# A change to a kernel

A Trainium2 kernel in Tile for eight cores. Each change is traced through the code before it is run; then its result is given, and at the end why.

## The inputs

From the reference program:

~~~python
kernel_name = 'mk_xattn_ffn_d1_seqx_r4_c04711'
~~~

The reference program's inputs, by name, type and shape, before any split over the cores:

~~~text
x: bfloat16 [4, 512, 256]
ctx_1024: bfloat16 [4, 512, 256]
L0_xattn_Wq: bfloat16 [256, 256]
L0_xattn_bq: bfloat16 [256]
L0_xattn_Wk: bfloat16 [256, 256]
L0_xattn_bk: bfloat16 [256]
L0_xattn_Wv: bfloat16 [256, 256]
L0_xattn_bv: bfloat16 [256]
L0_xattn_Wo: bfloat16 [256, 256]
L0_xattn_bo: bfloat16 [256]
L0_ffn_w1: bfloat16 [1024, 256]
L0_ffn_b1: bfloat16 [1024]
L0_ffn_w2: bfloat16 [256, 1024]
L0_ffn_b2: bfloat16 [256]
~~~

## The kernel

This version passes the check below.

~~~python
import numpy as np
import concourse.bass as bass
import concourse.tile as tile
from concourse import mybir
from concourse.libnrt import (
    PhysicalAddress,
    get_dma_mask_from_physical,
    logical_to_physical_core_id,
)
from concourse.kernels.custom_comms.operand import DstId, remote_transfer
BF = mybir.dt.bfloat16
FP16 = mybir.dt.float16
F32 = mybir.dt.float32
ALU = mybir.AluOpType
ACT = mybir.ActivationFunctionType
AX = mybir.AxisListType
ENG = mybir.EngineType
ALL8 = ("core_a", "core_b", "hbm")
L = 512
MAGIC = 1536.0
def input_shard_spec():
    batch = (("core_a", "core_b"), None, None)
    return {
        "x": batch,
        "ctx_1024": batch,
        "L0_xattn_Wq": ("hbm", None),
        "L0_xattn_bq": ("hbm",),
        "L0_xattn_Wk": ("hbm", None),
        "L0_xattn_bk": ("hbm",),
        "L0_xattn_Wv": ("hbm", None),
        "L0_xattn_bv": ("hbm",),
        "L0_ffn_w1": (ALL8, None),
        "L0_ffn_w2": (None, ALL8),
    }
def _tables():
    p = np.arange(128)
    m = np.arange(128)
    fwd = np.zeros((128, 2, 2, 2, 128))
    for tt in range(2):
        t = (2 * p + tt)[:, None]
        for par in range(2):
            ang = 2 * np.pi * (((2 * m + par)[None, :] * t) % L) / L
            fwd[:, tt, par, 0] = np.cos(ang)
            fwd[:, tt, par, 1] = np.sin(ang)
        fwd[:, tt, 0, 1, 0] = (-1.0) ** t[:, 0]
    fwd /= 16.0
    inv = np.zeros((128, 2, 3, 256))
    tau = np.arange(256)[None, :]
    for par in range(2):
        ang = 2 * np.pi * (((2 * m + par)[:, None] * tau) % L) / L
        inv[:, 0, par] = 2 * np.cos(ang)
        inv[:, 1, par] = 2 * np.sin(ang)
    inv[0, 0, 0] = 1.0
    inv[0, 1, 0] = (-1.0) ** tau[0]
    inv[:, :, 2] = -inv[:, :, 1]
    ident = np.eye(128)
    head = (p[:, None] // 16 == np.arange(8)[None, :]).astype(float)
    ind = np.zeros((128, 4, 32))
    ind[:, 0] = np.concatenate([head, head, head, head], 1)
    ind[:, 1] = np.concatenate([head, -head, head, -head], 1)
    ind[:, 2:4] = -ind[:, 0:2]
    dm = np.zeros((128, 16))
    for h in range(8):
        dm[h, h] = dm[8 + h, h] = 0.5
        dm[h, 8 + h] = 0.5
        dm[8 + h, 8 + h] = -0.5
    row = np.zeros((128, 128))
    row[0, 0] = L / 16.0
    f16 = np.float16
    sel = np.zeros((128, 128))
    for h in range(8):
        sel[h, h::8] = 1.0
    e0 = np.zeros((128, 128))
    e0[0] = 1.0
    cst = np.concatenate([ident, np.zeros((128, 128)), ind.reshape(128, 128), dm, row, sel, e0], 1).astype(f16)
    cst[:, 128:256] = (np.eye(128).astype(np.uint16) * 0x3F80).view(f16)
    return fwd.reshape(128, 1024).astype(f16), inv.reshape(128, 1536).astype(f16), cst
def kernel(tc, ins, outs):
    nc = tc.nc
    with (
        tc.sbuf_pool(name="sb", bufs=1) as sb,
        tc.psum_pool(name="psA", bufs=2) as psA,
        tc.psum_pool(name="psB", bufs=3) as psB,
        tc.psum_pool(name="psC", bufs=2) as psC,
        tc.psum_pool(name="psF", bufs=1) as psF,
        tc.manual_schedule(engines={ENG.PE, ENG.DVE, ENG.Activation, ENG.Pool}),
    ):
        _body(tc, nc, ins, outs, sb, psA, psB, psC, psF)
def _body(tc, nc, ins, outs, sb, psA, psB, psC, psF):
    out = outs[0]
    fwd_np, inv_np, cst_np = _tables()
    fwd_d = nc.inline_tensor(fwd_np, name="dft_fwd")
    inv_d = nc.inline_tensor(inv_np, name="dft_inv")
    cst_d = nc.inline_tensor(cst_np, name="consts")
    NC = cst_np.shape[1]
    x_d, ctx_d = ins["x"], ins["ctx_1024"]
    V, S, G, T = nc.vector, nc.scalar, nc.gpsimd, nc.tensor
    def row(ap):
        return ap.unsqueeze(0)
    def t(shape, dt, name):
        return sb.tile(shape, dt, name=name)
    def pa(shape, dt, name):
        return psA.tile(shape, dt, name=name, tag="A")
    def pb(shape, dt, name):
        return psB.tile(shape, dt, name=name, tag="B")
    def pcc(shape, dt, name):
        return psC.tile(shape, dt, name=name, tag="C")
    x_sb = t([128, 4, 256], BF, "x_sb")
    c_sb = t([128, 4, 256], BF, "c_sb")
    fwd = t([128, 2, 2, 2, 128], FP16, "fwd")
    inv = t([128, 2, 3, 256], FP16, "inv")
    cst = t([128, NC], FP16, "cst")
    wkq = t([128, 2, 256], BF, "wkq")
    wv = t([128, 256], BF, "wv")
    wo = t([128, 2, 256], BF, "wo")
    w12 = t([128, 2, 256], BF, "w12")
    bqk = t([128, 3, 128], BF, "bqk")
    b2 = t([128, 256], BF, "b2")
    bo = t([128, 256], BF, "bo")
    b1 = t([128, 1024], BF, "b1")
    xo = t([128, 2, 256], BF, "xo")
    def half(ap, h):
        return ap[0, h * 256 : (h + 1) * 256, :].rearrange("(p t) d -> p (t d)", t=2)
    def hv(tl, h):
        return tl[:, 2 * h : 2 * h + 2, :].rearrange("p t d -> p (t d)")
    dma = nc.sync.dma_start
    dma(hv(x_sb, 0), half(x_d, 0))
    dma(hv(x_sb, 1), half(x_d, 1))
    dma(
        c_sb[:].rearrange("p (h t) d -> p h (t d)", h=2),
        ctx_d[0, :, :].rearrange("(h p t) d -> p h (t d)", h=2, t=2),
    )
    dma(fwd[:].rearrange("p a b c d -> p (a b c d)"), fwd_d[:, :])
    dma(w12[:, 0], ins["L0_ffn_w1"][:, :])
    dma(w12[:, 1].rearrange("p (t f) -> p t f", t=2), ins["L0_ffn_w2"][:, :].rearrange("(t p) f -> p t f", p=128))
    dma(cst[:], cst_d[:, :])
    dma(wkq[:, 0], ins["L0_xattn_Wk"][:, :])
    dma(wkq[:, 1], ins["L0_xattn_Wq"][:, :])
    dma(wv[:], ins["L0_xattn_Wv"][:, :].rearrange("(h k) d -> k h d", k=16))
    dma(wo[:], ins["L0_xattn_Wo"][:, :].rearrange("(t p) c -> p t c", p=128))
    dma(bqk[:, 1, :], row(ins["L0_xattn_bk"][:]).broadcast_to([128, 128]))
    dma(bqk[:, 0, :], row(ins["L0_xattn_bq"][:]).broadcast_to([128, 128]))
    dma(bqk[:, 2, :], row(ins["L0_xattn_bv"][:]).broadcast_to([128, 128]))
    dma(inv[:].rearrange("p a b c -> p (a b c)"), inv_d[:, :])
    pid = nc.sync.partition_id()
    dma(xo[:], x_d[0, bass.ds((pid % 2) * 256, 256), :].rearrange("(t p) d -> p t d", p=128))
    dma(bo[:], row(ins["L0_xattn_bo"][:]).broadcast_to([128, 256]))
    dma(b1[:], row(ins["L0_ffn_b1"][:]).broadcast_to([128, 1024]))
    id16 = cst[:, 0:128]
    ident = cst[:, 128:256].bitcast(BF)
    ind = cst[:, 256:384].rearrange("p (a b) -> p a b", a=4)
    dmask = cst[0:16, 384:400]
    dc0 = cst[:, 400:528]
    sel = cst[0:16, 528:656]
    ones0 = cst[:, 656:784]
    zf = t([128, 512], BF, "zf")
    V.memset(zf[:], 0.0)
    eps = t([128, 1], F32, "eps")
    V.memset(eps[:], 1e-5)
    warm = t([128, 1], F32, "warm")
    S.preload_act_table_set("natural_log_exp_and_others")
    ones_f = t([128, 128], F32, "ones_f")
    G.memset(ones_f[:], 1.0 / (1024 * 256))
    mcol = t([128, 1], BF, "mcol")
    G.memset(mcol[:], -1.0 / 256)
    self_ = t([16, 128], F32, "self")
    mhalf = t([128, 1], F32, "mhalf")
    G.memset(mhalf[:], -0.5)
    half_ = t([128, 1], F32, "half")
    G.memset(half_[:], 0.5)
    pf = psF.tile([128, 512], F32, name="pf")
    def fill(n, cols=512):
        for _ in range(n):
            T.matmul(pf[:, 0:cols], lhsT=zf[:, 0:128], rhs=zf[:, 0:cols], start=True, stop=True)
    absall = t([128, 8, 2], F32, "absall")
    wall = [t([128, 8, 256], BF, f"wall{k}") for k in range(2)]
    oall = t([128, 2, 2, 128], FP16, "oall")
    yall = t([128, 2, 8, 256], BF, "yall")
    cm = tc.collective(
        replica_groups=[list(range(8))],
        shared_outs=[absall[:], wall[0][:], wall[1][:], oall[:], yall[:]],
        sems=12,
    )
    cc = cm.__enter__()
    s_abs, l_own, *rest = cc.sems
    s_w, s_pair, s_y = rest[0:2], rest[2:4], (rest[4:7], rest[7:10])
    groups = (((1, 2, 3), (4, 5), (6, 7)), ((1,), (2, 3, 4, 5), (6, 7)))
    st = t([128, 4, 6], F32, "st")
    mv = t([128, 4, 2], F32, "mv")
    lnv = t([128, 4], F32, "lnv")
    rstd = t([128, 4], F32, "rstd")
    V.bn_stats(st[:, 0, :], x_sb[:, 0, :])
    V.bn_stats(st[:, 1, :], x_sb[:, 1, :])
    V.bn_aggr(mv[:, 0, :], st[:, 0, :])
    V.bn_aggr(mv[:, 1, :], st[:, 1, :])
    V.bn_stats(st[:, 2, :], x_sb[:, 2, :])
    V.bn_stats(st[:, 3, :], x_sb[:, 3, :])
    V.bn_aggr(mv[:, 2, :], st[:, 2, :])
    V.bn_aggr(mv[:, 3, :], st[:, 3, :])
    for hh in range(2):
        r = slice(2 * hh, 2 * hh + 2)
        S.activation(lnv[:, r], mv[:, r, 1], ACT.Ln, bias=eps[:])
        S.activation(rstd[:, r], lnv[:, r], ACT.Exp, scale=-0.5)
    ce = t([128, 2, 256], FP16, "ce")
    cd = t([128, 2, 256], FP16, "cd")
    G.tensor_tensor(ce[:], c_sb[:, 0:2, :], c_sb[:, 2:4, :], ALU.add)
    G.tensor_tensor(cd[:, 1], c_sb[:, 1, :], c_sb[:, 3, :], ALU.subtract)
    G.dma_start(out=b2[:], in_=row(ins["L0_ffn_b2"][:]).broadcast_to([128, 256]))
    xn = t([128, 4, 256], FP16, "xn")
    for i in range(4):
        if i == 2:
            V.tensor_tensor(cd[:, 0], c_sb[:, 0, :], c_sb[:, 2, :], ALU.subtract)
        V.tensor_scalar(xn[:, i, :], x_sb[:, i, :], mv[:, i, 0:1], rstd[:, i : i + 1], ALU.subtract, ALU.mult)
    xe = t([128, 2, 256], FP16, "xe")
    xd = t([128, 2, 256], FP16, "xd")
    V.tensor_tensor(xe[:], xn[:, 0:2, :], xn[:, 2:4, :], ALU.add)
    V.tensor_tensor(xd[:], xn[:, 0:2, :], xn[:, 2:4, :], ALU.subtract)
    part = t([128, 2], F32, "part")
    junk = t([128, 256], BF, "junk")
    S.activation(junk[:], w12[:, 0], ACT.Abs, accum_out=part[:, 0:1])
    S.activation(junk[:], w12[:, 1], ACT.Abs, accum_out=part[:, 1:2])
    inc = cc.remote_dma_broadcast_einops(absall[:], part[:], remote_sem=s_abs, repeat="R p f -> S p R f", local_sem=l_own)
    def dft_part(pp, par, src):
        for dt_ in range(2):
            for tt in range(2):
                T.matmul(
                    pp[dt_][:, :, par, :],
                    lhsT=src[:, tt, dt_ * 128 : (dt_ + 1) * 128],
                    rhs=fwd[:, tt, par, :, :],
                    start=tt == 0,
                    stop=tt == 1,
                )
    wT = t([128, 3, 2, 128], BF, "wT")
    fill(10)
    cfp = [pb([128, 2, 2, 128], F32, f"cf_ps{d}") for d in range(2)]
    xfp = [[p([128, 2, 128], F32, f"xf_ps{cs}{d}") for d, p in enumerate(ps)] for cs, ps in enumerate(((pcc, pcc), (pb, pa)))]
    dft_part(cfp, 0, ce)
    dft_part(cfp, 1, cd)
    ps = pa([128, 3, 2, 128], BF, "ps_wT")
    for k in range(2):
        for d in range(2):
            T.transpose(ps[:, k, d, :], wkq[:, k, d * 128 : (d + 1) * 128], ident)
    def dft_x(par, src):
        for cs in range(2):
            for d in range(2):
                for tt in range(2):
                    T.matmul(
                        xfp[cs][d][:, par, :],
                        lhsT=src[:, tt, d * 128 : (d + 1) * 128],
                        rhs=fwd[:, tt, par, cs, :],
                        start=tt == 0,
                        stop=tt == 1,
                    )
    dft_x(0, xe)
    dft_x(1, xd)
    cf = t([128, 2, 2, 2, 128], FP16, "cf")
    S.copy(cf[:, 0], cfp[0][:])
    S.copy(wT[:, 0:2], ps[:, 0:2])
    V.tensor_copy(cf[:, 1], cfp[1][:])
    cc.wait_inc(s_abs, inc, acquire=[absall[:]])
    xf = t([128, 2, 2, 2, 128], FP16, "xf")
    tot = t([128, 2], F32, "tot")
    V.tensor_reduce(tot[:], absall[:].rearrange("p r k -> p k r"), AX.X, ALU.add)
    for cs in range(2):
        S.copy(xf[:, 0, cs], xfp[cs][0][:])
        V.tensor_copy(xf[:, 1, cs], xfp[cs][1][:])
    def proj(f, k, cs, p):
        for dt_ in range(2):
            T.matmul(
                p[:],
                lhsT=wT[:, k, dt_, :],
                rhs=f[:, dt_, cs],
                start=dt_ == 0,
                stop=dt_ == 1,
            )
            if dt_ == 0 and cs == 0:
                T.matmul(
                    p[:, 0, 0:1],
                    lhsT=bqk[:, 1 - k, :],
                    rhs=dc0[:, 0:1],
                    start=False,
                    stop=False,
                    skip_group_check=True,
                )
    wop = t([128, 2, 256], BF, "wop")
    for j in range(2):
        for ct in range(2):
            G.tensor_copy(
                wop[:, j, ct * 128 : (ct + 1) * 128].rearrange("p (k h) -> p k h", h=8),
                wo[:, j, ct * 128 : (ct + 1) * 128].rearrange("p (h k) -> p k h", k=16),
            )
    K = t([128, 2, 2, 128], FP16, "K")
    KX = t([128, 2, 128], FP16, "KX")
    G.memset(K[:, 1, 0, 0:1], 0.0)
    kf = [pb([128, 2, 128], F32, f"kf{cs}") for cs in range(2)]
    qf = [pcc([128, 2, 128], F32, f"qf{cs}") for cs in range(2)]
    def flat(ap):
        return ap.rearrange("p a b -> p (a b)")
    proj(cf, 0, 0, kf[0])
    proj(cf, 0, 1, kf[1])
    proj(xf, 1, 0, qf[0])
    for d in range(2):
        T.transpose(ps[:, 2, d, :], wv[:, d * 128 : (d + 1) * 128], ident)
    proj(xf, 1, 1, qf[1])
    pm = pa([128, 2], F32, "pm")
    T.matmul(pm[:], lhsT=ones_f[:], rhs=tot[:], start=True, stop=True)
    S.copy(K[:, 0], kf[0][:])
    S.copy(flat(K[:, 1])[:, 1:256], flat(kf[1][:])[:, 1:256])
    S.copy(KX[:, 0, 0:1], kf[1][:, 0, 0:1])
    S.copy(wT[:, 2], ps[:, 2])
    G.tensor_copy(flat(KX[:])[:, 1:256], flat(K[:, 0])[:, 1:256])
    qs = t([128, 2, 128], FP16, "qs")
    P1 = t([128, 2, 2, 128], FP16, "P1")
    P2 = t([128, 2, 2, 128], FP16, "P2")
    V.tensor_tensor(P1[:, 0], qf[0][:], K[:, 0], ALU.mult)
    S.copy(qs[:], qf[0][:])
    mw = t([128, 4], F32, "mw")
    V.tensor_scalar(mw[:, 0:2], pm[:], 1e-5, None, ALU.max)
    V.tensor_tensor(P1[:, 1], qf[1][:], K[:, 1], ALU.mult)
    V.tensor_tensor(P2[:, 1], qf[1][:], KX[:], ALU.mult)
    V.tensor_tensor(P2[:, 0], qs[:], K[:, 1], ALU.mult)
    vf = [pb([128, 2, 128], F32, f"vf{cs}") for cs in range(2)]
    for cs in range(2):
        for par in range(2):
            dc = cs == 0 and par == 0
            for dt_ in range(2):
                T.matmul(
                    vf[cs][:, par, :],
                    lhsT=cf[:, dt_, cs, par, :],
                    rhs=wT[:, 2, dt_, :],
                    start=dt_ == 0,
                    stop=dt_ == 1 and not dc,
                )
            if dc:
                T.matmul(
                    vf[cs][:, par, :],
                    lhsT=dc0,
                    rhs=bqk[:, 2, :].rearrange("p (h k) -> p k h", k=16),
                    start=False,
                    stop=True,
                )
    Vv = t([128, 2, 2, 128], FP16, "Vv")
    VX = t([128, 2, 128], FP16, "VX")
    S.copy(Vv[:, 0], vf[0][:])
    S.copy(flat(Vv[:, 1]), flat(vf[1][:]))
    S.copy(VX[:], vf[0][:])
    S.copy(VX[0:1, 0, :], vf[1][0:1, 0, :])
    S.copy(Vv[0:1, 1, 0, :], zf[0:1, 0:128])
    SC = 256.0 / (L * 16)
    gt = t([128, 2, 256], BF, "gt")
    lt = t([128, 2, 256], BF, "lt")
    qw = t([128, 2, 256], BF, "qw")
    def below(k):
        V.tensor_scalar(lt[:, k], w12[:, k], thr[:, 2 + k : 3 + k], None, ALU.is_lt)
    def above(k):
        V.tensor_scalar(gt[:, k], w12[:, k], thr[:, k : k + 1], None, ALU.is_gt)
    thr = t([128, 4], F32, "thr")
    G.tensor_scalar(thr[:, 0:2], mw[:, 0:2], 0.5, None, ALU.mult)
    G.tensor_scalar(thr[:, 2:4], mw[:, 0:2], -0.5, None, ALU.mult)
    G.tensor_scalar(lt[:, 1], w12[:, 1], thr[:, 3:4], None, ALU.is_lt)
    Psb = t([128, 2, 2, 32], FP16, "Psb")
    pP = [pa([128, 2, 32], F32, f"pP{cs}") for cs in range(2)]
    for cs, P in ((0, P1), (1, P2)):
        for par in range(2):
            for j in range(2) if cs == 0 else (1, 0):
                T.matmul(
                    pP[cs][:, par, :],
                    lhsT=P[:, j, par, :],
                    rhs=ind[:, par + (2 if cs and j == 0 else 0), :],
                    start=j == cs,
                    stop=j == 1 - cs,
                )
    corr = pa([32, 256], F32, "corr")
    order = [(0, 0), (0, 1), (1, 0), (1, 1)]
    V.tensor_scalar(Psb[:, 0], pP[0][:], SC, None, ALU.mult)
    V.tensor_scalar(Psb[:, 1], pP[1][:], SC, None, ALU.mult)
    below(0)
    above(0)
    idQ = t([128, 128], FP16, "idQ")
    V.tensor_scalar(idQ[:], id16, 127.0, None, ALU.mult)
    V.tensor_copy(self_[:], sel)
    G.tensor_tensor(qw[:, 0], gt[:, 0], lt[:, 0], ALU.subtract)
    G.tensor_scalar(gt[:, 1], w12[:, 1], thr[:, 1:2], None, ALU.is_gt)
    G.tensor_tensor(qw[:, 1], gt[:, 1], lt[:, 1], ALU.subtract)
    xb = t([128, 2, 256], F32, "xb")
    xm = t([128, 2], F32, "xm")
    xc0 = t([128, 2, 256], FP16, "xc0")
    for n, (cs, par) in enumerate(order):
        T.matmul(corr[:], lhsT=Psb[:, cs, par, :], rhs=inv[:, cs, par, :], start=n == 0, stop=n == 3)
    v16 = t([32, 16], F32, "v16")
    v8 = t([32, 8], F32, "v8")
    V.max(v16[:, 0:8], corr[:])
    swap = [(i ^ 8) for i in range(32)]
    nown = t([32, 1], F32, "nown")
    V.tensor_scalar(nown[:], v16[:, 0:1], -1.0, None, ALU.mult)
    V.stream_shuffle(v16[:, 8:16], v16[:, 0:8], swap)
    nb = t([32, 1], F32, "nb")
    V.tensor_reduce(nb[:], v16[:], AX.X, ALU.max, negate=True)
    V.max(v8[:], v16[:])
    pwo = pcc([128, 2, 256], BF, "pwo")
    pwm = pcc([128, 2], F32, "pwm")
    for ct in range(2):
        for j in range(2):
            T.transpose(pwo[:, ct, j * 128 : (j + 1) * 128], wop[:, j, ct * 128 : (ct + 1) * 128], ident)
    for ct in range(2):
        for j in range(2):
            T.matmul(pwm[:, ct : ct + 1], lhsT=wop[:, j, ct * 128 : (ct + 1) * 128], rhs=mcol[:], start=j == 0, stop=j == 1)
    fill(1)
    pw = [pb([128, 2, 128], BF, f"pw{k}") for k in range(2)]
    def turn_w(k):
        for d in range(2):
            T.transpose(pw[k][:, d, :], qw[:, k, d * 128 : (d + 1) * 128], ident)
    turn_w(0)
    fill(3)
    Ex = t([16, 256], FP16, "Ex")
    S.activation(Ex[:], corr[0:16, :], ACT.Exp, bias=nown[0:16, :])
    shift = t([16, 1], F32, "shift")
    S.activation(shift[:], v16[0:16, 0:1], ACT.Exp, bias=nb[0:16, :])
    dm = t([16, 16], FP16, "dm")
    S.activation(dm[:], dmask, ACT.Copy, scale=shift[:])
    qwT = t([128, 2, 256], BF, "qwT")
    S.copy(qwT[:, 0], pw[0][:].rearrange("p a b -> p (a b)"))
    inc = cc.remote_dma_broadcast_einops(
        wall[0][:], qwT[:, 0], remote_sem=s_w[0], repeat="R p f -> S p R f", local_sem=l_own
    )
    E6 = t([16, 6], F32, "E6")
    ssum = t([16, 1], F32, "ssum")
    S.activation(E6[:], v8[0:16, 0:6], ACT.Exp, bias=nb[0:16, :], accum_out=ssum[:])
    woT = t([128, 2, 256], BF, "woT")
    S.copy(woT[:], pwo[:])
    W = t([16, 256], FP16, "W")
    V.scalar_tensor_tensor(W[:], corr[0:16, :], v8[0:16, 5:6], Ex[:], ALU.is_ge, ALU.mult)
    def residual(i):
        V.scalar_tensor_tensor(xb[:, i], xo[:, i], 1.0, bo[:], ALU.mult, ALU.add, accum_out=xm[:, i : i + 1])
    residual(0)
    pW = pa([128, 2, 16], F32, "pW")
    for tt in range(2):
        T.matmul(pW[:, tt, :], lhsT=W[:].rearrange("h (p t) -> h t p", t=2)[:, tt, :], rhs=dm[:], start=True, stop=True)
    fill(1)
    WT = t([128, 2, 16], FP16, "WT")
    V.tensor_copy(WT[:], pW[:])
    residual(1)
    V.tensor_scalar(xm[:], xm[:], -1.0 / 256, None, ALU.mult)
    pF = pb([128, 2, 2, 8], F32, "pF")
    for cs in range(2):
        for par in range(2):
            for tt in range(2):
                T.matmul(
                    pF[:, cs, par, :],
                    lhsT=fwd[:, tt, par, cs, :],
                    rhs=WT[:, tt, par * 8 : par * 8 + 8],
                    start=tt == 0,
                    stop=tt == 1,
                )
    turn_w(1)
    S.copy(qwT[:, 1], pw[1][:].rearrange("p a b -> p (a b)"))
    woC = t([128, 2, 256], FP16, "woC")
    wom = t([128, 2], F32, "wom")
    S.copy(wom[:], pwm[:])
    for ct in range(2):
        S.activation(woC[:, ct], pwo[:, ct], ACT.Identity, bias=wom[:, ct : ct + 1])
    for i in range(2):
        S.activation(xc0[:, i], xb[:, i], ACT.Identity, bias=xm[:, i : i + 1])
    prs = pa([128, 1], F32, "prs")
    T.matmul(prs[:], lhsT=self_[:], rhs=ssum[:], start=True, stop=True)
    fill(3)
    Fs = t([128, 2, 2, 8], FP16, "Fs")
    V.tensor_copy(Fs[:], pF[:])
    PA = t([128, 2, 2, 128], FP16, "PA")
    PB = t([128, 2, 2, 128], FP16, "PB")
    RI = t([128, 2, 2, 128], FP16, "RI")
    def hk(ap):
        return ap.rearrange("p a (k h) -> p a k h", h=8)
    def bc(cs):
        return Fs[:, cs].unsqueeze(2).broadcast_to([128, 2, 16, 8])
    V.tensor_tensor(hk(PA[:, 0]), hk(Vv[:, 0]), bc(0), ALU.mult)
    V.tensor_tensor(hk(PB[:, 0]), hk(Vv[:, 1]), bc(1), ALU.mult)
    G.tensor_tensor(hk(PB[:, 1]), hk(VX[:]), bc(1), ALU.mult)
    cc.remote_dma_broadcast_einops(
        wall[1][:], qwT[:, 1], remote_sem=s_w[1], repeat="R p f -> S p R f", local_sem=l_own
    )
    rc = t([128, 1], F32, "rc")
    V.reciprocal(rc[:], prs[:])
    V.tensor_tensor(RI[:, 0], PA[:, 0], PB[:, 0], ALU.subtract)
    V.tensor_tensor(hk(PA[:, 1]), hk(Vv[:, 1]), bc(0), ALU.mult)
    V.tensor_tensor(RI[:, 1], PA[:, 1], PB[:, 1], ALU.add)
    woQ = t([128, 2, 256], FP16, "woQ")
    V.reciprocal(mw[:, 3:4], mw[:, 0:1])
    V.tensor_scalar(woQ[:], woC[:], 127.0, None, ALU.mult)
    V.tensor_scalar(mw[:, 2:3], mw[:, 3:4], ((1.0 + 1e-5) / 256) ** 0.5, None, ALU.mult)
    osb = t([128, 2, 2, 128], FP16, "osb")
    po = [[pool([128, 128], F32, f"po{i}{hf}") for hf, pool in enumerate((pcc, pb))] for i in range(2)]
    for cs in range(2):
        for i in range(2):
            for hf in range(2):
                for par in range(2):
                    T.matmul(
                        po[i][hf][:],
                        lhsT=RI[:, cs, par, :],
                        rhs=inv[:, cs, par + (hf if par else 0), i * 128 : (i + 1) * 128],
                        start=cs + par == 0,
                        stop=cs + par == 2,
                    )
    for i in range(2):
        V.tensor_scalar(osb[:, i, 0], po[i][0][:], rc[:], None, ALU.mult)
        S.activation(osb[:, i, 1], po[i][1][:], ACT.Copy, scale=rc[:])
        for arm in tc.SwitchCoreId([ENG.Pool], n=128):
            me = arm.logical % 8
            node = arm.node_id_4 & 1
            transfers = []
            taken = 0
            for hf in (0, 1):
                pd = logical_to_physical_core_id(arm.logical - me % 2 + hf, node, trn_type="TRN2")
                to = PhysicalAddress.from_phys(pd)
                free = get_dma_mask_from_physical(arm.pa.phys, pd) & ~taken
                eng = [e for e in range(16) if free >> e & 1][:8]
                mask = sum(1 << e for e in eng)
                taken |= mask
                assert len(eng) == 8
                transfers.append(
                    remote_transfer(
                        dst_ids=[DstId(rid=to.rid, pnc=to.pnc)],
                        dma_engine_mask=mask,
                        remote_sem=s_pair[i].sem,
                        src=osb[:, i, hf],
                        dst=oall[:, i, me % 2],
                    )
                )
            cc.remote_dma_fused(transfers, local_sem=l_own)
        cc.wait_inc(s_pair[i], 16, acquire=[oall[:, i]])
    cc.wait_inc(
        l_own,
        3 * G.remote_dma_broadcast_local_sem_inc + 32,
        acquire_for_writing=[part[:], qwT[:], osb[:]],
        block_collective=True,
    )
    for k in range(2):
        cc.wait_inc(s_w[k], inc, acquire=[wall[k][:]])
    S.preload_act_table_set("gelu_and_others")
    xc = [pcc([128, 257], F32, f"xc{i}") for i in range(2)]
    xs = [pb([128, 257], F32, f"xs{i}") for i in range(2)]
    xr = pb([128, 2, 256], F32, "xr")
    VS = ((1.0 + 1e-5) / 256) ** 0.5 / 127
    for i in range(2):
        V.memset(xs[i][:, 256:257], 1e-10)
        V.memset(xc[i][:, 256:257], 1e-5 / VS)
    def head(p, i, eye):
        T.matmul(p[:, 0:256], lhsT=eye, rhs=xc0[:, i, :], start=True, stop=False)
    def heads(p, i, w):
        for s in range(2):
            T.matmul(p[:, 0:256], lhsT=oall[:, i, s, :], rhs=w[:, s, :], start=False, stop=s == 1)
    for i in range(2):
        head(xs[i], i, id16)
        head(xc[i], i, idQ[:])
    for i in range(2):
        heads(xs[i], i, woC)
        heads(xc[i], i, woQ)
    def rows(i, parts):
        for k in parts:
            if k < 2:
                T.matmul(xr[:, i], lhsT=ones0, rhs=(bo, b2)[k][:], start=k == 0, stop=False)
            elif k == 2:
                T.matmul(xr[:, i], lhsT=ident, rhs=xo[:, i, :], start=False, stop=False)
            else:
                T.matmul(xr[:, i], lhsT=oall[:, i, k - 3, :], rhs=woT[:, k - 3, :], start=False, stop=k == 4)
    rows(0, range(5))
    xqT = t([128, 2, 2, 128], BF, "xqT")
    x1b = t([128, 2, 256], F32, "x1b")
    xsq = t([128, 257], BF, "xsq")
    mx = [t([128, 8], F32, f"mx_{i}") for i in range(2)]
    q16 = [t([128, 256], FP16, f"q16_{i}") for i in range(2)]
    dg = t([128, 128], BF, "dg")
    xq = t([128, 256], BF, "xq")
    def var(i):
        S.activation(xsq[:], xc[i][:], ACT.Square, scale=mw[:, 2:3], accum_out=mx[i][:, 1:2])
        G.tensor_tensor(mx[i][:, 3:4], mx[i][:, 1:2], half_[:], ALU.pow)
    def amax(i):
        V.tensor_reduce(mx[i][:, 4:5], xs[i][:], AX.X, ALU.max, apply_absolute_value=True)
    def inv_amax(i):
        V.reciprocal(mx[i][:, 5:6], mx[i][:, 4:5])
    def quant(i):
        V.tensor_scalar(q16[i][:], xc[i][:, 0:256], mx[i][:, 5:6], MAGIC, ALU.mult, ALU.add)
    def bias_scale(i):
        V.tensor_scalar(dg[:], ident, mx[i][:, 3:4], mx[i][:, 5:6], ALU.mult, ALU.mult)
    def inv_rms(i):
        V.reciprocal(mx[i][:, 7:8], mx[i][:, 3:4])
    def deq(i):
        V.tensor_tensor(mx[i][:, 6:7], mx[i][:, 4:5], mx[i][:, 7:8], ALU.mult)
    px = [pa([128, 2, 128], (FP16, BF)[i], f"px_{i}") for i in range(2)]
    def turn(i):
        for d in range(2):
            T.transpose(px[i][:, d, :], (q16[0], xq)[i][:, d * 128 : (d + 1) * 128], (id16, ident)[i])
    var(0)
    amax(0)
    inv_amax(0)
    quant(0)
    turn(0)
    bias_scale(0)
    var(1)
    S.activation(xqT[:, 0], px[0][:], ACT.Copy, bias=-MAGIC)
    S.copy(x1b[:, 0], xr[:, 0])
    inv_rms(0)
    amax(1)
    deq(0)
    inv_amax(1)
    inv_rms(1)
    quant(1)
    deq(1)
    V.tensor_scalar(xq[:], q16[1][:], -MAGIC, mx[1][:, 6:7], ALU.add, ALU.mult)
    ph = {}
    def bias1(i, n):
        ph[i, n] = (pb, pcc)[i]([128, 512], F32, f"ph_{i}{n}")
        T.matmul(ph[i, n][:], lhsT=(dg[:], ones0)[i], rhs=b1[:, n * 512 : (n + 1) * 512], start=True, stop=False)
    bias1(1, 0)
    bias1(0, 0)
    h = t([128, 2, 1026], BF, "h")
    am = t([128, 2, 8], F32, "am")
    sq = t([128, 1024], BF, "sq")
    hq = t([128, 2, 1024], FP16, "hq")
    hT = t([128, 2, 8, 128], BF, "hT")
    pt = {}
    def ffn1(i, n):
        for d in range(2):
            T.matmul(
                ph[i, n][:],
                lhsT=xqT[:, i, d, :],
                rhs=wall[0][:, 4 * n : 4 * n + 4, d * 128 : (d + 1) * 128],
                start=False,
                stop=d == 1,
            )
        S.activation(h[:, i, n * 512 : (n + 1) * 512], ph[i, n][:], ACT.Gelu, scale=1.0 if i else mx[i][:, 6:7])
    V.memset(h[:, :, 1024:1025], 1e-5 * 1e-5**0.5)
    def absmax(i, n):
        src = h[:, i, n * 512 : (n + 1) * 512 + (2 - i) * n]
        dst = am[:, i, n : n + 1] if n or i else h[:, i, 1025:1026]
        V.tensor_reduce(dst, src, AX.X, ALU.max, apply_absolute_value=True)
    def scale(i):
        if i:
            V.tensor_scalar(am[:, i, 3:4], am[:, i, 1:2], am[:, i, 0:1], 1.0 / 127.0, ALU.max, ALU.mult)
            y_scale(0)
        else:
            V.tensor_scalar(am[:, i, 3:4], am[:, i, 1:2], 1.0 / 127.0, None, ALU.mult)
        V.reciprocal(am[:, i, 4:5], am[:, i, 3:4])
        V.tensor_scalar(hq[:, i], h[:, i, 0:1024], am[:, i, 4:5], MAGIC, ALU.mult, ALU.add)
    pieces = (((0, 3), (3, 6), (6, 8)), ((0, 2), (2, 4), (4, 8)))
    def transposes(i):
        pt[i] = [p([128, b - a, 128], FP16, f"pt_{i}{a}") for (a, b), p in zip(pieces[i], (pa, pa, pcc))]
        for (a, b), p in zip(pieces[i], pt[i]):
            for f in range(a, b):
                T.transpose(p[:, f - a, :], hq[:, i, f * 128 : (f + 1) * 128], id16)
    def integers(i, k):
        a, b = pieces[i][k]
        S.activation(hT[:, i, a:b], pt[i][k][:], ACT.Copy, bias=-MAGIC)
    def ffn2(i, pools):
        py = [p([128, 256 // len(pools)], F32, f"py_{i}{c}") for c, p in enumerate(pools)]
        for fs in [range(*k) for k in pieces[i]]:
            for c, p in enumerate(py):
                n = 256 // len(pools)
                for f in fs:
                    T.matmul(
                        p[:],
                        lhsT=hT[:, i, f, :],
                        rhs=wall[1][:, f, c * n : (c + 1) * n],
                        start=f == 0,
                        stop=f == 7,
                    )
        return py
    def rms_a(i):
        S.activation(sq[:], h[:, i, 0:1024], ACT.Square, accum_out=am[:, i, 5:6])
    def rms_b(i):
        G.tensor_scalar(am[:, i, 5:6], am[:, i, 5:6], 1.0 / 1024.0, 1e-5, ALU.mult, ALU.add)
        G.tensor_tensor(am[:, i, 6:7], am[:, i, 5:6], mhalf[:], ALU.pow)
    def y_scale(i):
        V.scalar_tensor_tensor(am[:, i, 7:8], am[:, i, 6:7], am[:, i, 3:4], mw[:, 1:2], ALU.mult, ALU.mult)
    def result(i, py, c):
        n = py[c].shape[-1]
        k = slice(c * n, (c + 1) * n)
        V.scalar_tensor_tensor(yall[:, i, 0, k], py[c][:], am[:, i, 7:8], x1b[:, i, k], ALU.mult, ALU.add)
    ov = out[:, :, :].rearrange("b (s i p) d -> p i (b s) d", s=2, i=2)
    def send(i, c, pieces):
        k = slice(c * 256 // pieces, (c + 1) * 256 // pieces)
        for arm in tc.SwitchCoreId([ENG.Pool], n=256):
            me = arm.logical % 8
            node = arm.node_id_4 & 1
            phys = [logical_to_physical_core_id(arm.logical - me + r, node, trn_type="TRN2") for r in range(8)]
            to = PhysicalAddress.from_phys(phys[0])
            masks = [get_dma_mask_from_physical(q, phys[0]) for q in phys]
            for sem, g in zip(s_y[i], groups[i]):
                if me in g:
                    cc.remote_dma_fused(
                        [
                            remote_transfer(
                                dst_ids=[DstId(rid=to.rid, pnc=to.pnc)],
                                dma_engine_mask=masks[me],
                                remote_sem=sem.sem,
                                src=yall[:, i, 0, k],
                                dst=yall[:, i, me, k],
                            )
                        ],
                        local_sem=l_own,
                    )
                    if i and c:
                        n = (1 + pieces) * bin(masks[me]).count("1")
                        cc.wait_inc(l_own, n, acquire_for_writing=[yall[:, :, 0]], block_collective=True)
                if not me and c == pieces - 1:
                    n = pieces * sum(bin(masks[r]).count("1") for r in g)
                    cc.wait_inc(sem, n, acquire=[yall[:, i, g[0] : g[-1] + 1]])
    def store():
        for arm in tc.SwitchCoreId([ENG.SP], n=256):
            if arm.logical % 8:
                continue
            for i in range(2):
                for g in groups[i]:
                    r = slice(0 if g[0] == 1 else g[0], g[-1] + 1)
                    nc.sync.dma_start(ov[:, i, r], yall[:, i, r])
    ffn1(0, 0)
    bias1(0, 1)
    ffn1(0, 1)
    turn(1)
    absmax(0, 0)
    V.tensor_copy(xqT[:, 1], px[1][:])
    rms_a(0)
    rows(1, range(5))
    bias1(1, 1)
    ffn1(1, 0)
    ffn1(1, 1)
    absmax(0, 1)
    scale(0)
    rms_b(0)
    transposes(0)
    for k in range(3):
        integers(0, k)
    absmax(1, 0)
    absmax(1, 1)
    scale(1)
    py0 = ffn2(0, (pcc,))
    transposes(1)
    rms_a(1)
    integers(1, 0)
    integers(1, 1)
    S.copy(x1b[:, 1], xr[:, 1])
    result(0, py0, 0)
    V.tensor_scalar(hT[:, 1, 4:8], pt[1][2][:], -MAGIC, None, ALU.add)
    rms_b(1)
    send(0, 0, 1)
    py1 = ffn2(1, (pcc, pa))
    y_scale(1)
    V.tensor_copy(am[:, 1, 2:3], x1b[:, 1, 255:256])
    for c in range(2):
        result(1, py1, c)
        send(1, c, 2)
    store()
    cm.__exit__(None, None, None)
~~~

## The check

Each version is built for the chip and then run in the instruction-level simulator with its race detector on. The run must end, and the outputs must be finite and agree with the reference within bounds. A version can fail by a data race, a semaphore race, a deadlock, NaN or inf, wrong values, a read of memory that it has not written, or a refusal by the build. The simulator fills memory that was never written with NaN and refuses most reads of bytes that still belong to an earlier tile. Tile gives a tile its slot at its first write; tiles of one tag take their slots in the order in which the code first writes them, while other ready work may be reordered; a deadlock over slots is found when the kernel is built.

## Change 1, to the kernel above

~~~diff
--- before.py
+++ after.py
@@ -184,7 +184,7 @@
     cc = cm.__enter__()
     s_abs, l_own, *rest = cc.sems
     s_w, s_pair, s_y = rest[0:2], rest[2:4], (rest[4:7], rest[7:10])
-    groups = (((1, 2, 3), (4, 5), (6, 7)), ((1,), (2, 3, 4, 5), (6, 7)))
+    groups = (((1, 2, 3), (4, 5, 6, 7)), ((1,), (4, 5), (2, 3), (6, 7)))
     st = t([128, 4, 6], F32, "st")
     mv = t([128, 4, 2], F32, "mv")
     lnv = t([128, 4], F32, "lnv")
~~~

### Trace

1. The diff has one hunk, and it changes the tuple `groups`.
   - `groups[0]` goes from three groups to two: `(1, 2, 3)` and `(4, 5, 6, 7)`.
   - `groups[1]` goes from three groups to four: `(1,)`, `(4, 5)`, `(2, 3)`, `(6, 7)`.
   - Places touched: `send` (semaphores `s_y`, remote writes into `yall`, waits on `l_own`), and `store` (reads of `yall`). No tile, tag, PSUM bank or shape changes.

2. Semaphore supply. `sems=12` is unpacked as `s_abs, l_own, *rest`, so `rest` has 10. `s_w` takes `rest[0:2]`, `s_pair` takes `rest[2:4]`, and `s_y` is `(rest[4:7], rest[7:10])`. Each half i therefore has exactly three semaphores. The old tuple had three groups per half, one semaphore each.

3. Half i=0. `zip(s_y[0], groups[0])` gives two pairs: `rest[4]` with (1,2,3) and `rest[5]` with (4,5,6,7). `rest[6]` goes unused. With `send(0, 0, 1)`, c=0 and pieces=1, so `k` is 0:256.
   - Core 4, for example, sends `yall[:, 0, 0, 0:256]` into core 0's `yall[:, 0, 4, 0:256]`, raising `rest[5]`.
   - Core 0 waits for `n = 1 * sum(bin(masks[r]).count("1") for r in g)` over r = 4..7, which is the sum of all four senders' increments.
   - Is a partial arrival able to meet that wait? No: n is the whole total, and each of the four senders contributes only its own mask count once. The acquire is `yall[:, 0, 4:8]`.

4. Does the store for i=0 match? In `store`, g=(1,2,3) gives `r = slice(0, 4)` and g=(4,5,6,7) gives `slice(4, 8)`. Slot 0 is written locally by `result(0, py0, 0)`; slots 1..7 are acquired. Nothing in half 0 is left out, and the unused `rest[6]` has neither an increment nor a wait in these lines.

5. Half i=1 in `send(1, 0, 2)` and `send(1, 1, 2)`. `zip(s_y[1], groups[1])` pairs `rest[7]` with (1,), `rest[8]` with (4,5), `rest[9]` with (2,3). Python's `zip` stops at the shorter sequence, so the fourth group (6,7) is never visited.
   - First trip, c=0: core 1 sends columns 0:128 on `rest[7]`; cores 4 and 5 on `rest[8]`; cores 2 and 3 on `rest[9]`. For core 6, `me in g` is false three times.
   - Last trip, c=1: the same for columns 128:256. Core 0 waits with `c == pieces - 1` on three semaphores, each for 2 times the group's mask counts, acquiring `yall[:, 1, 1:2]`, `yall[:, 1, 4:6]` and `yall[:, 1, 2:4]`.

6. Does the swapped order of (4,5) and (2,3) harm? Each group owns its own semaphore on sender and receiver alike, because both use the same `zip`. The waits on core 0 are met by arrivals from other cores that do not depend on core 0's waiting. The order closes as harmless.

7. Who writes `yall[:, 1, 6]` and `yall[:, 1, 7]` on core 0? The writers of `yall` are `result` (only index 0 of the third axis) and the `dst=yall[:, i, me, k]` of the transfers. With i=1 and me=6 or 7 that transfer no longer exists. No memset of `yall` appears, and it is a separate tile of a bufs=1 pool.

8. Who reads them? `store` loops `for g in groups[i]` without `zip`, so it visits all four groups for i=1: slices 0:2, 4:6, 2:4 and 6:8. The last issues `nc.sync.dma_start(ov[:, 1, 6:8], yall[:, 1, 6:8])` on core 0. Those 2 x 256 bf16 per partition were never written by anyone, and no wait could bring them, since no increment is missing: the run does not hang here, it reads.

9. A second effect concerns cores 6 and 7. The final `cc.wait_inc(l_own, n, acquire_for_writing=[yall[:, :, 0]], block_collective=True)` sits inside `if me in g` with `i and c`, so these cores skip it. Their half-0 send still raises `l_own`, and nothing in these lines collects it. How the collective's exit treats such an increment is not printed; it could be objected to, but that is not shown.

10. Weighing. The omission of group (6,7) is certain on every schedule: core 0 stores two rows that no instruction filled. Those bytes hold the never-written fill, so the forecast is a read of unwritten memory; if that read were let through, NaN would reach the output. The uncollected `l_own` on cores 6 and 7 is a lesser possibility. A pass is not expected.

Verdict before the run: it reads memory that it has not written, or goes out of bounds (chance of passing: 2 in 100).

### Result

The version failed with a semaphore race.

~~~text
concourse.bass_interp.WorkerRaceCondition: Worker process crashed during simulation: 7 (exit code 1), 8 (exit code 1)
Worker 7 raised bass_rust.SemaphoreRace: Pool (I-6253) clears semaphore 102:collective_1_88 from 136 to 0 but is not ordered after these increments of it, which may then land after it:
Pool (I-889) (incremented it to 88)
(The other workers' errors are in this exception's `raised`, and on stderr.)
~~~

## Trying a fix

Steps 5 and 9 found it. `zip` drops `(6, 7)`, so workers 7 and 8, likely cores 6 and 7, skip the last `l_own` wait. I-889, likely their half-0 send, reaches 88 uncollected; I-6253 clears semaphore 102 from 136. `s_y[1]` must hold four semaphores; half 0 needs two.

~~~diff
--- before.py
+++ after.py
@@ -184,5 +184,5 @@
     cc = cm.__enter__()
     s_abs, l_own, *rest = cc.sems
-    s_w, s_pair, s_y = rest[0:2], rest[2:4], (rest[4:7], rest[7:10])
+    s_w, s_pair, s_y = rest[0:2], rest[2:4], (rest[4:6], rest[6:10])
     groups = (((1, 2, 3), (4, 5, 6, 7)), ((1,), (4, 5), (2, 3), (6, 7)))
     st = t([128, 4, 6], F32, "st")
~~~

Two and four semaphores match the two and four groups, within the ten of `rest`. Cores 6 and 7 send half 1 again and collect all three of their sends on `l_own`; core 0 acquires rows 6 and 7 before `store` reads them. The remaining risk is the reordered waits of half 1, but each has its own semaphore and its full total, and none of them blocks Pool. A pass is likely. Chance of passing: 92 in 100.

The patched version passed the check.

The pass confirms that giving half 1 a fourth semaphore removes the reported race; the patched version was not run on a chip. It does not prove which send I-889 is; the try marks that as likely. The patch cures the fault: cores 6 and 7 send half 1 again and collect those counts. It gives up no part of the change, and uses the semaphore that half 0 left idle. Lengthening `store`'s list needed no mend.

## Why change 1 failed

The rule comes from the message: a semaphore's clear must be ordered after every earlier increment of it. Before the change each half had three groups for three semaphores, so every sending core reached the closing blocking wait on `l_own`. Without that wait, counts that the join pads in for skipped arms can likely stand in for a real send's, and nothing orders the clear after it.

On a chip the late increment itself is not shown to do damage, but the same truncation does: core 0's `store` walks `groups[1]` without `zip` and writes `yall[:, 1, 6:8]`, which nothing filled, into `out` (not run).

The trace in hindsight. Step 9 held the cause and let it go: "How the collective's exit treats such an increment is not printed; it could be objected to, but that is not shown." The check lists a semaphore race among the failures, so the uncollected count deserved to be followed.

Step 10 then called it "a lesser possibility" and ranked core 0's store first. The message names only workers 7 and 8; why no read of unwritten memory was reported on core 0 is not shown.

Steps 5, 7 and 8 found a real second fault, the unwritten `yall[:, 1, 6:8]`; no run reported it, and the patched version does not have it, because its `zip` reaches `(6, 7)`.

To carry over. When a grouping table consumed by `zip` with a semaphore list changes length, compare both lengths per half, and for every core left out list its earlier increments and the wait that would have collected them before the semaphore's clear.
